# First version of a five-engine, hand-synchronised kernel for the conv attention, token self-attention and top-2 expert block, with a three-slot PSUM ring shared across image-pipelined loops

A Trainium2 kernel in raw Bass, reviewed for correctness before it was run.

## The reference

~~~python
import numpy as np
import jax
import jax.numpy as jnp
def _softmax(x, axis=-1):
    return jax.nn.softmax(x, axis=axis)
def _gelu(x):
    return jax.nn.gelu(x, approximate=True)
def _silu(x):
    return jax.nn.silu(x)
def _sigmoid(x):
    return jax.nn.sigmoid(x)
def _layernorm(x, axis=-1, eps=1e-05):
    m = jnp.mean(x, axis=axis, keepdims=True)
    v = jnp.var(x, axis=axis, keepdims=True)
    return (x - m) / jnp.sqrt(v + eps)
def _scatter_add(tgt, idx, src, axis=0):
    return tgt.at[idx].add(src)
def _segment_sum(src, seg, n):
    return jax.ops.segment_sum(src, seg, n)
kernel_name = 'mk_conv_attn_hybrid_d2_conv_nchw128_r2_78ef41'
def setup_inputs(seed: int=0):
    np.random.seed(seed)
    _w = jnp.asarray
    def _rec_inputs():
        import jax
        import jax.numpy as jnp
        _gk = jax.random.key(seed)
        x = -0.0005207 + 1.001 * jax.random.normal(jax.random.fold_in(_gk, 1), (4, 64, 32, 32), jnp.float32)
        return x
    x = _rec_inputs()
    def _L0_conv_setup():
        import jax, jax.numpy as jnp
        import numpy as np
        B, C, H, W = (4, 64, 32, 32)
        MEDIA_C = 32
        key = jax.random.key(seed)
        ks = jax.random.split(key, 5)
        return {'x': jax.random.normal(ks[0], (B, C, H, W), dtype=jnp.float32), 'wq': jax.random.normal(ks[1], (MEDIA_C, C), dtype=jnp.float32) * (1.0 / np.sqrt(C)), 'wk': jax.random.normal(ks[2], (MEDIA_C, C), dtype=jnp.float32) * (1.0 / np.sqrt(C)), 'wv': jax.random.normal(ks[3], (MEDIA_C, C), dtype=jnp.float32) * (1.0 / np.sqrt(C)), 'wo': jax.random.normal(ks[4], (C, MEDIA_C), dtype=jnp.float32) * (1.0 / np.sqrt(MEDIA_C))}
    _L0_conv_all = _L0_conv_setup()
    _L0_conv_in = {k: v for k, v in _L0_conv_all.items() if k in ('wq', 'wk', 'wv', 'wo')}
    del _L0_conv_all
    def _L1_attn_setup():
        import jax, jax.numpy as jnp
        import numpy as np
        key = jax.random.key(seed)
        inputs = jax.random.normal(key, (4, 2048, 64), dtype=jnp.float32)
        return {'inputs': inputs}
    _L1_attn_all = _L1_attn_setup()
    _L1_attn_in = {k: v for k, v in _L1_attn_all.items() if k in ()}
    del _L1_attn_all
    def _L1_ffn_setup():
        import jax, jax.numpy as jnp
        import numpy as np
        B, N, D, C, E, K = (8, 4096, 64, 64, 8, 2)
        key = jax.random.key(seed)
        k0, k1, k2 = jax.random.split(key, 3)
        x = jax.random.normal(k0, (B, N, D), dtype=jnp.float32)
        router_w = jax.random.normal(k1, (D, E), dtype=jnp.float32) * 0.05
        router_b = jnp.zeros((E,), dtype=jnp.float32)
        expert_w = jax.random.normal(k2, (E, D, C), dtype=jnp.float32) * (1.0 / np.sqrt(D))
        expert_b = jnp.zeros((E, C), dtype=jnp.float32)
        return {'x': x, 'router_w': router_w, 'router_b': router_b, 'expert_w': expert_w, 'expert_b': expert_b}
    _L1_ffn_all = _L1_ffn_setup()
    _L1_ffn_in = {k: v for k, v in _L1_ffn_all.items() if k in ('router_w', 'router_b', 'expert_w', 'expert_b')}
    del _L1_ffn_all
    return {'x': x, 'L0_conv_wq': _L0_conv_in['wq'], 'L0_conv_wk': _L0_conv_in['wk'], 'L0_conv_wv': _L0_conv_in['wv'], 'L0_conv_wo': _L0_conv_in['wo'], 'L1_ffn_router_w': _L1_ffn_in['router_w'], 'L1_ffn_router_b': _L1_ffn_in['router_b'], 'L1_ffn_expert_w': _L1_ffn_in['expert_w'], 'L1_ffn_expert_b': _L1_ffn_in['expert_b']}
def reference(x, L0_conv_wq, L0_conv_wk, L0_conv_wv, L0_conv_wo, L1_ffn_router_w, L1_ffn_router_b, L1_ffn_expert_w, L1_ffn_expert_b):
    import jax
    import jax.numpy as jnp
    def _L0_conv_ref(x, wq, wk, wv, wo):
        import jax, jax.numpy as jnp
        import numpy as np
        B, C, H, W = (4, 64, 32, 32)
        MEDIA_C = 32
        b, c, h, w = x.shape
        n = h * w
        xf = x.reshape(b, c, n)
        q = jnp.einsum('mc,bcn->bmn', wq, xf)
        k = jnp.einsum('mc,bcn->bmn', wk, xf)
        v = jnp.einsum('mc,bcn->bmn', wv, xf)
        att = jnp.einsum('bmi,bmj->bij', k, q)
        att = jax.nn.softmax(att, axis=2)
        agg = jnp.einsum('bij,bmj->bmi', att, v)
        out = x + jnp.einsum('cm,bmn->bcn', wo, agg).reshape(b, c, h, w)
        return out
    def _L1_attn_ref(inputs):
        import jax, jax.numpy as jnp
        import numpy as np
        scores = jnp.einsum('bqd,bkd->bqk', inputs, inputs)
        weights = jax.nn.softmax(scores, axis=-1)
        out = jnp.einsum('bqk,bkd->bqd', weights, inputs)
        return out
    def _L1_ffn_ref(x, router_w, router_b, expert_w, expert_b):
        import jax, jax.numpy as jnp
        import numpy as np
        B, N, D, C, E, K = (8, 4096, 64, 64, 8, 2)
        router_probs = jax.nn.softmax(x @ router_w + router_b, axis=-1)
        top_p, top_i = jax.lax.top_k(router_probs, K)
        top_p = top_p / jnp.sum(top_p, axis=-1, keepdims=True)
        expert_out = jnp.einsum('bnd,edc->bnec', x, expert_w) + expert_b
        gathered = jnp.take_along_axis(expert_out, top_i[..., None], axis=2)
        return jnp.einsum('bnk,bnkc->bnc', top_p, gathered)
    def _gn(v, G=32, eps=1e-05):
        B_, C_, H_, W_ = v.shape
        g = v.reshape(B_, G, C_ // G, H_, W_)
        m = jnp.mean(g, axis=(2, 3, 4), keepdims=True)
        s = jnp.var(g, axis=(2, 3, 4), keepdims=True)
        return ((g - m) / jnp.sqrt(s + eps)).reshape(v.shape)
    def _ln_c(v, eps=1e-06):
        m = jnp.mean(v, axis=1, keepdims=True)
        s = jnp.var(v, axis=1, keepdims=True)
        return (v - m) / jnp.sqrt(s + eps)
    def _ln_t(v, eps=1e-05):
        m = jnp.mean(v, axis=-1, keepdims=True)
        s = jnp.var(v, axis=-1, keepdims=True)
        return (v - m) / jnp.sqrt(s + eps)
    def _to_tokens(v):
        B_, C_, H_, W_ = v.shape
        return v.reshape(B_, C_, H_ * W_).transpose(0, 2, 1)
    def _from_tokens(t, like):
        B_, C_, H_, W_ = like.shape
        return t.transpose(0, 2, 1).reshape(B_, C_, H_, W_)
    x = _L0_conv_ref(x, L0_conv_wq, L0_conv_wk, L0_conv_wv, L0_conv_wo)
    t = _to_tokens(x)
    t = t + _L1_attn_ref(_ln_t(t))
    t = t + _L1_ffn_ref(_ln_t(t), L1_ffn_router_w, L1_ffn_router_b, L1_ffn_expert_w, L1_ffn_expert_b)
    x = _from_tokens(t, x)
    return x
_drawn_inputs = setup_inputs
def setup_inputs(seed=0):
    import zlib
    import numpy as np
    out = dict(_drawn_inputs(seed))
    spreads = {'L1_ffn_router_b': (0.0, 0.1), 'L1_ffn_expert_b': (0.0, 0.274)}
    factors = {}
    for name, (base, spread) in spreads.items():
        noise = np.random.default_rng([zlib.crc32(name.encode()), seed]).standard_normal(out[name].shape)
        drawn = base * np.exp(spread * noise) if base else spread * noise
        out[name] = jnp.asarray(drawn.astype(out[name].dtype))
    for name, factor in factors.items():
        out[name] = (out[name] * factor).astype(out[name].dtype)
    return out
~~~

## The kernel

A first version; none has passed the check yet.

The kernel runs the whole block for four images in raw Bass. Each engine has its own program, and image i+1's first attention overlaps image i's second attention and expert stage. Every PSUM intermediate except the sums in `acc1` and `acc2` passes through a three-slot ring whose order is fixed by the lists `FIRST`, `BODY` and `LAST`, from which fill counts and release waits are derived. Precision is kept by splitting operands into a rounded float32r (or fp16) part and a remainder stacked on the partitions. The first softmax subtracts its row maximum through two extra contraction rows, and the second uses a constant shift because the normalised tokens bound the scores.

~~~python
from contextlib import ExitStack
import concourse.bass as bass
from concourse import mybir
ALU = mybir.AluOpType
ACT = mybir.ActivationFunctionType
AX = mybir.AxisListType
F32 = mybir.dt.float32
F32R = mybir.dt.float32r
F16 = mybir.dt.float16
P = 128
B, C, N, M, E = 4, 64, 1024, 32, 8
CHUNK = 512
T = N // P
EPS = 1e-5
ONE = M
ROW = 3 * M
SHIFT = float(C) / 2
LOWEST = -3.0e38
RING = 3
MX_AT = [[0], [1], [2, 3], [4], [5], [6], [7], []]
FIRST = ["w3", "wo", "q", "k", "vx"] + [f"mx{i}" for i in range(T)] + ["mrow"] + [f"st{j}" for j in range(T)] + ["po"]
BODY = ["q", "k", "vx", "uT"]
LAST = ["uT"]
for j in range(T):
    BODY += [f"s{j}"] + [f"mx{i}" for i in MX_AT[j]] + ["yT-"] * (j == 3)
    LAST += [f"s{j}"] + ["yT-"] * (j == 3)
BODY += ["mrow"]
for j in range(T):
    BODY += [f"st{j}"] + {0: ["oT"], 3: ["wT"], 5: ["rt"], 6: ["e0"], 7: ["e1"]}.get(j, [])
BODY += ["e2", "po", "gT", "e3"]
LAST += ["oT", "wT", "rt", "e0", "gT", "e1", "e2", "e3", "yT"]
assert len(BODY) % RING == 0
def col(tile):
    return (tile % 2) * CHUNK + (tile // 2) * P
def build(nc, x, wq, wk, wv, wo, rw, rb, ew, eb, out):
    ctx = ExitStack()
    with ctx:
        def sb(name, shape, dt=F32):
            return ctx.enter_context(nc.sbuf_tensor(name, shape, dt))
        def sem(name):
            return ctx.enter_context(nc.semaphore(name))
        ident = sb("ident", [P, P])
        ident_h = sb("ident_h", [P, P], F16)
        ident_r = sb("ident_r", [P, P], F32R)
        minus_half = sb("minus_half", [P, T])
        shift = sb("shift", [P, 1])
        ramp = sb("ramp", [P, T, E])
        w3 = sb("w3", [ROW, 2, C])
        wo4 = sb("wo4", [C, 4, M])
        w1 = sb("w1", [P, 2, 3, M], F32R)
        w2 = sb("w2", [P, 2, 3, M], F32R)
        vx1 = sb("vx1", [P, M + C], F32R)
        vx2 = sb("vx2", [P, M + C], F32R)
        wo_blk = sb("wo_blk", [P, 2, C + 1])
        e_in = sb("e_in", [P, E, C])
        e1 = sb("e1", [P, E * C], F32R)
        e2 = sb("e2", [P, E * C], F32R)
        r_in = sb("r_in", [P, E])
        r1 = sb("r1", [P, E], F32R)
        r2 = sb("r2", [P, E], F32R)
        rb_all = sb("rb_all", [P, E])
        eb_in = sb("eb_in", [T * E, C])
        eb_blk = sb("eb_blk", [T * E, T, C])
        tile_mask = sb("tile_mask", [T * E, T])
        xin = sb("xin", [P, B + 1, N])
        xst = sb("xst", [P, N], F32R)
        qst = sb("qst", [P, N], F32R)
        kst = sb("kst", [P, N], F32R)
        val = sb("val", [P, T, C])
        xt = sb("xt", [P, T, C])
        rowmax = sb("rowmax", [P, T])
        nmax = sb("nmax", [P, T, ROW + 2], F32R)
        nmax_f = sb("nmax_f", [P, T])
        prob1 = sb("prob1", [P, 2, N])
        prob2 = sb("prob2", [P, 2, N])
        agg = sb("agg", [P, CHUNK])
        rinv1 = sb("rinv1", [P, T])
        tok1 = sb("tok1", [P, T, C])
        tdiv = sb("tdiv", [P, T, C])
        stats1 = sb("stats1", [P, T, 6])
        sm1 = sb("sm1", [P, 6, T])
        u = sb("u", [P, T, C])
        uhl = sb("uhl", [P, T, 3, C], F16)
        zst = sb("zst", [P, N], F16)
        zsw = sb("zsw", [P, N], F16)
        rsum2 = sb("rsum2", [P, T])
        rinv2 = sb("rinv2", [P, T])
        att2 = sb("att2", [P, CHUNK])
        tok2 = sb("tok2", [P, T, C])
        odiv = sb("odiv", [P, T, C])
        stats2 = sb("stats2", [P, T, 6])
        sm2 = sb("sm2", [P, 6, T])
        wdup = sb("wdup", [P, T, 2, C])
        wst = sb("wst", [P, N], F32R)
        lg = sb("lg", [P, T, E])
        lg2 = sb("lg2", [P, T, E])
        cand = sb("cand", [P, T, E])
        pick1 = sb("pick1", [P, T, E])
        pick2 = sb("pick2", [P, T, E])
        gm = sb("gm", [P, 8, T])
        gate = sb("gate", [P, 2 * T, E])
        gate_t = sb("gate_t", [T * E, P])
        prod = sb("prod", [P, 2, 2, E, C])
        half = sb("half", [P, 2, E // 2, C])
        quart = sb("quart", [P, 2, E // 4, C])
        ysum = sb("ysum", [P, T, C])
        ybias = sb("ybias", [P, T, C])
        yres = sb("yres", [P, T, C])
        y = sb("y", [P, T, C])
        ob = sb("ob", [P, CHUNK])
        ring = ctx.enter_context(nc.psum_tensor("ring", [P, RING, 2, CHUNK], F32))
        acc1 = ctx.enter_context(nc.psum_tensor("acc1", [P, CHUNK], F32))
        acc2 = ctx.enter_context(nc.psum_tensor("acc2", [P, CHUNK], F32))
        s_fill = sem("ring_filled")
        s_const = sem("const_ready")
        s_pool = sem("pool_step")
        s_shift = sem("shift_ready")
        s_w3 = sem("w3_loaded")
        s_wol = sem("wo_loaded")
        s_ew = sem("experts_loaded")
        s_x = [sem(f"x_loaded{b}") for b in range(B)]
        s_wr1 = sem("weights_rounded")
        s_wts = sem("weights_split")
        s_wblk = sem("wo_blk_ready")
        s_er = sem("experts_rounded")
        s_es = sem("experts_split")
        s_xr = sem("x_rounded")
        s_xs = sem("x_split")
        s_qkr = sem("qk_rounded")
        s_qks = sem("qk_split")
        s_vx = sem("v_and_x_ready")
        s_mx = sem("rowmax_ready")
        s_nm = sem("negmax_split")
        s_mrow = sem("maxrow_ready")
        s_p1 = sem("probs1_ready")
        s_av1 = sem("agg_summed")
        s_agg = sem("agg_ready")
        s_po = sem("projection_read")
        s_t1 = sem("tok1_step")
        s_tk1 = sem("tok1_ready")
        s_ln1 = sem("ln1_step")
        s_ve1 = sem("var1_ready")
        s_rs1 = sem("rstd1_ready")
        s_un = sem("u_step")
        s_u = sem("uhl_ready")
        s_z = sem("z_ready")
        s_p2 = sem("probs2_ready")
        s_av2 = sem("att2_summed")
        s_att2 = sem("att2_ready")
        s_oT = sem("att2_read")
        s_t2 = sem("rinv2_ready")
        s_tk2 = sem("tok2_ready")
        s_ln2 = sem("ln2_step")
        s_ve2 = sem("var2_ready")
        s_rs2 = sem("rstd2_ready")
        s_w = sem("w_ready")
        s_wr = sem("w_rounded")
        s_ws = sem("w_split")
        s_lg = sem("logits_ready")
        s_top = sem("top2_step")
        s_gap = sem("logit_gap_ready")
        s_eg = sem("gap_exp_ready")
        s_gs = sem("gates_step")
        s_gate = sem("gates_ready")
        s_gt = sem("gates_transposed")
        s_gb = sem("expert_bias_summed")
        s_gbs = sem("ybias_ready")
        s_prod = sem("prods_ready")
        s_half = sem("prods_used")
        s_tree = sem("tree_step")
        s_y = sem("y_ready")
        s_ob = sem("out_ready")
        s_out = sem("out_stored")
        RELEASE = {"w3": (s_wts, 3, 3), "wo": (s_wblk, 2, 2), "q": (s_qks, 2, 1), "k": (s_qks, 2, 2), "vx": (s_vx, 2, 2),
                   "mrow": (s_mrow, 1, 1), "po": (s_po, 1, 1), "uT": (s_z, 2, 2), "oT": (s_oT, 1, 1),
                   "wT": (s_ws, 1, 1), "rt": (s_lg, 1, 1), "gT": (s_gt, 1, 1), "yT": (s_ob, 1, 2), "yT-": (s_ob, 1, 2)}
        RELEASE.update({f"mx{i}": (s_mx, T, i + 1) for i in range(T)})
        RELEASE.update({f"st{j}": (s_p1, T, j + 1) for j in range(T)})
        RELEASE.update({f"s{j}": (s_p2, T, j + 1) for j in range(T)})
        RELEASE.update({f"e{g}": (s_prod, T // 2, g + 1) for g in range(T // 2)})
        NEXT = {"q", "k", "vx", "mrow", "po"} | {f"mx{i}" for i in range(T)} | {f"st{j}" for j in range(T)}
        def release(name, part, i):
            s, per, at = RELEASE[name]
            image = i + (part == "body" and name in NEXT) - (name == "yT-")
            return s, image * per + at
        def place(part, name, i):
            if part == "first":
                idx = FIRST.index(name)
                return idx % RING, idx, (FIRST[idx - RING], "first", 0) if idx >= RING else None
            if part == "body":
                idx = BODY.index(name)
                before = (BODY[idx - RING], "body", i if idx >= RING else i - 1)
                return (len(FIRST) + idx) % RING, len(FIRST) + i * len(BODY) + idx, before
            idx = LAST.index(name)
            before = (LAST[idx - RING], "last", B - 1) if idx >= RING else (BODY[idx - RING], "body", B - 2)
            return (len(FIRST) + idx) % RING, len(FIRST) + (B - 1) * len(BODY) + idx, before
        class Steps:
            def __init__(self, engine, s, per_image, b):
                self.engine, self.s, self.per, self.base, self.n = engine, s, per_image, b * per_image, 0
            def then(self, instruction):
                self.n += 1
                instruction.then_inc(self.s, 1)
                self.engine.wait_ge(self.s, self.base + self.n)
            def end(self):
                assert self.n == self.per, (self.n, self.per)
        block = ctx.enter_context(nc.Block())
        @block.sync
        def _(sp):
            for h in range(2):
                sp.dma_start(xin[h * C:(h + 1) * C, 0, :], x[0].rearrange("c h w -> c (h w)")).then_inc(s_x[0], 16)
                for n, w in enumerate((wq, wk, wv)):
                    sp.dma_start(w3[n * M:(n + 1) * M, h, :], w).then_inc(s_w3, 16)
            sp.wait_ge(s_const, 1)
            for h in range(2):
                sp.dma_start(wo4[:, 2 * h, :], wo).then_inc(s_wol, 16)
            for b in range(1, B):
                for h in range(2):
                    sp.dma_start(xin[h * C:(h + 1) * C, b, :], x[b].rearrange("c h w -> c (h w)")).then_inc(s_x[b], 16)
            for h in range(2):
                sp.dma_start(e_in[h * C:(h + 1) * C, :, :], ew.rearrange("e d c -> d e c")).then_inc(s_ew, 16)
                sp.dma_start(r_in[h * C:(h + 1) * C, :], rw).then_inc(s_ew, 16)
            sp.dma_start(rb_all[:, :], rb.rearrange("(a e) -> a e", a=1).to_broadcast([P, E])).then_inc(s_ew, 16)
            for t in range(T):
                sp.dma_start(eb_in[t * E:(t + 1) * E, :], eb).then_inc(s_ew, 16)
            def store(b, image):
                sp.wait_ge(s_ob, b + 2)
                for h in range(2):
                    sp.dma_start(image[:, h * CHUNK:(h + 1) * CHUNK], ob[h * C:(h + 1) * C, :]).then_inc(s_out, 16)
            flat = out.rearrange("b c h w -> (b c) (h w)")
            with sp.Fori(0, B - 1) as i:
                store(i, flat[bass.ds(i * C, C), :])
            store(B - 1, flat[(B - 1) * C:B * C, :])
            sp.wait_ge(s_out, 2 * 16 * B)
        @block.gpsimd
        def _(pool):
            pool.memset(wo4[:, :, :], 0.0).then_inc(s_const, 1)
            pool.memset(ident[:, :], 0.0).then_inc(s_pool, 1)
            pool.wait_ge(s_pool, 1)
            pool.affine_select(out=ident[:, :], in_=ident[:, :], compare_op=ALU.not_equal, fill=1.0, base=0,
                               pattern=[[-1, P]], channel_multiplier=1).then_inc(s_const, 1)
            pool.memset(nmax[:, :, :].bitcast(F32), 0.0)
            pool.memset(val[:, :, M + 1:C], 0.0)
            pool.memset(val[:, :, ONE:ONE + 1], 1.0).then_inc(s_const, 1)
            pool.memset(wo_blk[:, :, :], 0.0).then_inc(s_const, 1)
            pool.memset(minus_half[:, :], -0.5)
            pool.memset(y[:, :, :], 0.0)
            pool.memset(gate[:, T:2 * T, :], 0.0)
            pool.memset(xin[:, B, :], 0.0)
            for e in range(E):
                last = pool.memset(ramp[:, :, e:e + 1], float(E - e))
            pool.memset(tile_mask[:, :], 1.0).then_inc(s_pool, 1)
            pool.wait_ge(s_pool, 2)
            pool.affine_select(out=tile_mask[:, :], in_=tile_mask[:, :], compare_op=ALU.is_ge, fill=0.0, base=0,
                               pattern=[[-E, T]], channel_multiplier=1).then_inc(s_pool, 1)
            pool.wait_ge(s_pool, 3)
            pool.affine_select(out=tile_mask[:, :], in_=tile_mask[:, :], compare_op=ALU.is_ge, fill=0.0, base=E - 1,
                               pattern=[[E, T]], channel_multiplier=-1).then_inc(s_const, 1)
            def rstd(b, s_ve, s_rs, sm):
                pool.wait_ge(s_ve, b + 1)
                pool.tensor_tensor(sm[:, 3, :], sm[:, 2, :], minus_half[:, :], ALU.pow).then_inc(s_rs, 1)
            def sum_experts(b):
                tree = Steps(pool, s_tree, 2 * (T // 2) + 1, b)
                for g in range(T // 2):
                    if g == 3 and b is not B - 1:
                        rstd(b + 1, s_ve1, s_rs1, sm1)
                    pool.wait_ge(s_prod, (T // 2) * b + g + 1)
                    p = prod[:, g % 2]
                    pool.tensor_tensor(half[:, :, :, :], p[:, :, 0:4, :], p[:, :, 4:8, :], ALU.add).then_inc(s_half, 1)
                    pool.wait_ge(s_half, (T // 2) * b + g + 1)
                    tree.then(pool.tensor_tensor(quart[:, :, :, :], half[:, :, 0:2, :], half[:, :, 2:4, :], ALU.add))
                    tree.then(pool.tensor_tensor(ysum[:, 2 * g:2 * g + 2, :], quart[:, :, 0, :], quart[:, :, 1, :], ALU.add))
                tree.then(pool.tensor_tensor(yres[:, :, :], ysum[:, :, :], tok2[:, :, :], ALU.add))
                tree.end()
                pool.wait_ge(s_gbs, b + 1)
                pool.tensor_tensor(y[:, :, :], yres[:, :, :], ybias[:, :, :], ALU.add).then_inc(s_y, 1)
            rstd(0, s_ve1, s_rs1, sm1)
            with pool.Fori(0, B - 1) as i:
                rstd(i, s_ve2, s_rs2, sm2)
                sum_experts(i)
            rstd(B - 1, s_ve2, s_rs2, sm2)
            sum_experts(B - 1)
        @block.tensor
        def _(pe):
            def take(part, name, i):
                k, _, before = place(part, name, i)
                if before:
                    pe.wait_ge(*release(*before))
                return ring[:, k]
            def flat(buf):
                return buf.rearrange("p a n -> p (a n)")
            def project(part, i, b):
                for which, name in ((0, "q"), (1, "k")):
                    buf = take(part, name, i)
                    if which == 0:
                        pe.wait_ge(s_xs, b + 1)
                    for h in range(2):
                        rows = xst[:, h * CHUNK:(h + 1) * CHUNK]
                        pe.matmul(buf[0:ROW, h, :], w1[:, which].rearrange("p r m -> p (r m)"), rows, start=True, stop=False)
                        mm = pe.matmul(buf[0:ROW, h, :], w2[:, which].rearrange("p r m -> p (r m)"), rows, start=False, stop=True)
                    mm.then_inc(s_fill, 1)
                buf = take(part, "vx", i)
                for tile in range(T):
                    toks = xst[:, col(tile):col(tile) + P]
                    o = (tile % 4) * (M + C)
                    pe.matmul(buf[:, tile // 4, o:o + M + C], toks, vx1[:, :], start=True, stop=False)
                    mm = pe.matmul(buf[:, tile // 4, o:o + M + C], toks, vx2[:, :], start=False, stop=True)
                mm.then_inc(s_fill, 1)
            def max_scores(part, i, b, tile):
                buf = take(part, f"mx{tile}", i)
                if tile == 0:
                    pe.wait_ge(s_qks, 2 * (b + 1))
                for h in range(2):
                    mm = pe.matmul(buf[:, h, :], kst[0:ROW, col(tile):col(tile) + P], qst[0:ROW, h * CHUNK:(h + 1) * CHUNK],
                                   start=True, stop=True)
                mm.then_inc(s_fill, 1)
            def max_row(part, i, b):
                buf = take(part, "mrow", i)
                pe.wait_ge(s_nm, 2 * (b + 1))
                for tile in range(T):
                    c = col(tile)
                    mm = pe.matmul(flat(buf)[0:ROW + 2, c:c + P], nmax[:, tile, :], ident_r[:, :], start=True, stop=True)
                mm.then_inc(s_fill, 1)
            def scores1(part, i, b, j):
                buf = take(part, f"st{j}", i)
                if j == 0:
                    pe.wait_ge(s_mrow, b + 1)
                for h in range(2):
                    mm = pe.matmul(buf[:, h, :], qst[0:ROW + 2, col(j):col(j) + P], kst[0:ROW + 2, h * CHUNK:(h + 1) * CHUNK],
                                   start=True, stop=True)
                mm.then_inc(s_fill, 1)
            def weigh(acc, stationary, prob, j, s_p, s_sum, b):
                pe.wait_ge(s_p, T * b + j + 1)
                for h in range(2):
                    mm = pe.matmul(acc[h * C:(h + 1) * C, :], stationary[:, j, :], prob[:, j % 2, h * CHUNK:(h + 1) * CHUNK],
                                   start=(j == 0), stop=(j == T - 1))
                if j == T - 1:
                    mm.then_inc(s_sum, 1)
            def project_out(part, i, b):
                buf = take(part, "po", i)
                pe.wait_ge(s_agg, b + 1)
                for t in range(4):
                    o = (t % 2) * 2 * (C + 1)
                    mm = pe.matmul(buf[:, t // 2, o:o + 2 * (C + 1)], agg[:, t * P:(t + 1) * P],
                                   wo_blk[:, :, :].rearrange("p h c -> p (h c)"), start=True, stop=True)
                mm.then_inc(s_fill, 1)
            def u_transposed(part, i, b):
                buf = take(part, "uT", i)
                pe.wait_ge(s_u, b + 1)
                for which in range(2):
                    half_buf = buf[:, which, :].bitcast(F16)
                    for tile in range(T):
                        c = col(tile)
                        mm = pe.transpose(half_buf[:, c:c + P], uhl[:, tile, which:which + 2, :].rearrange("p a c -> p (a c)"),
                                          ident_h[:, :])
                mm.then_inc(s_fill, 1)
            def scores2(part, i, b, j):
                buf = take(part, f"s{j}", i)
                if j == 0:
                    pe.wait_ge(s_z, 2 * (b + 1))
                z = zst[:, col(j):col(j) + P]
                for h in range(2):
                    pe.matmul(buf[:, h, :], z, zst[:, h * CHUNK:(h + 1) * CHUNK], start=True, stop=False)
                    mm = pe.matmul(buf[:, h, :], z, zsw[:, h * CHUNK:(h + 1) * CHUNK], start=False, stop=True)
                mm.then_inc(s_fill, 1)
            y_flat = y[:, :, :].rearrange("p t c -> p (t c)")
            def back_transposed(part, i, name, src, s_src, value):
                buf = take(part, name, i)
                pe.wait_ge(s_src, value)
                for t in range(4):
                    mm = pe.transpose(buf[:, 0, t * P:(t + 1) * P], src[:, t * P:(t + 1) * P], ident[:, :])
                mm.then_inc(s_fill, 1)
            def w_transposed(part, i, b):
                buf = take(part, "wT", i)
                pe.wait_ge(s_w, b + 1)
                for tile in range(T):
                    c = col(tile)
                    mm = pe.transpose(flat(buf)[:, c:c + P], wdup[:, tile].rearrange("p a c -> p (a c)"), ident[:, :])
                mm.then_inc(s_fill, 1)
            def route(part, i, b):
                buf = take(part, "rt", i)
                pe.wait_ge(s_ws, b + 1)
                for tile in range(T):
                    toks = wst[:, col(tile):col(tile) + P]
                    pe.matmul(buf[:, 0, tile * E:(tile + 1) * E], toks, r1[:, :], start=True, stop=False)
                    mm = pe.matmul(buf[:, 0, tile * E:(tile + 1) * E], toks, r2[:, :], start=False, stop=True)
                mm.then_inc(s_fill, 1)
            def experts(part, i, b, g):
                buf = take(part, f"e{g}", i)
                for h in range(2):
                    toks = wst[:, col(2 * g + h):col(2 * g + h) + P]
                    pe.matmul(buf[:, h, :], toks, e1[:, :], start=True, stop=False)
                    mm = pe.matmul(buf[:, h, :], toks, e2[:, :], start=False, stop=True)
                mm.then_inc(s_fill, 1)
            def gates_transposed(part, i, b):
                buf = take(part, "gT", i)
                pe.wait_ge(s_gate, b + 1)
                pe.transpose(buf[:, 0, 0:P], gate[:, :, :].rearrange("p t e -> p (t e)"), ident[:, :]).then_inc(s_fill, 1)
            def expert_bias(b):
                pe.wait_ge(s_gt, b + 1)
                pe.matmul(acc2[:, :], gate_t[:, :], eb_blk[:, :, :].rearrange("p t c -> p (t c)"),
                          start=True, stop=True).then_inc(s_gb, 1)
            buf = take("first", "w3", 0)
            pe.wait_ge(s_const, 2)
            pe.wait_ge(s_w3, 6 * 16)
            pe.transpose(buf[:, 0, 0:ROW], w3[:, :, :].rearrange("p a c -> p (a c)"), ident[0:ROW, 0:ROW]).then_inc(s_fill, 1)
            buf = take("first", "wo", 0)
            pe.wait_ge(s_wol, 2 * 16)
            pe.transpose(buf[:, 0, 0:C], wo4[:, :, :].rearrange("p a m -> p (a m)"), ident[0:C, 0:C]).then_inc(s_fill, 1)
            pe.wait_ge(s_wts, 3)
            project("first", 0, 0)
            for tile in range(T):
                max_scores("first", 0, 0, tile)
            max_row("first", 0, 0)
            for j in range(T):
                scores1("first", 0, 0, j)
                if j:
                    weigh(acc1, val, prob1, j - 1, s_p1, s_av1, 0)
            weigh(acc1, val, prob1, T - 1, s_p1, s_av1, 0)
            pe.wait_ge(s_wblk, 2)
            project_out("first", 0, 0)
            pe.wait_ge(s_es, 3)
            for name in FIRST[-RING:]:
                pe.wait_ge(*release(name, "first", 0))
            with pe.Fori(0, B - 1) as i:
                project("body", i, i + 1)
                u_transposed("body", i, i)
                for j in range(T):
                    scores2("body", i, i, j)
                    if j == 1:
                        pe.wait_ge(s_gbs, i)
                    if j:
                        weigh(acc2, u, prob2, j - 1, s_p2, s_av2, i)
                    for tile in MX_AT[j]:
                        max_scores("body", i, i + 1, tile)
                    if j == 3:
                        back_transposed("body", i, "yT-", y_flat, s_y, i)
                max_row("body", i, i + 1)
                weigh(acc2, u, prob2, T - 1, s_p2, s_av2, i)
                for j in range(T):
                    scores1("body", i, i + 1, j)
                    if j:
                        weigh(acc1, val, prob1, j - 1, s_p1, s_av1, i + 1)
                    if j == 0:
                        back_transposed("body", i, "oT", att2, s_att2, i + 1)
                    if j == 3:
                        w_transposed("body", i, i)
                    if j == 5:
                        route("body", i, i)
                    if j == 6:
                        experts("body", i, i, 0)
                    if j == 7:
                        experts("body", i, i, 1)
                weigh(acc1, val, prob1, T - 1, s_p1, s_av1, i + 1)
                experts("body", i, i, 2)
                project_out("body", i, i + 1)
                gates_transposed("body", i, i)
                experts("body", i, i, 3)
                expert_bias(i)
            b = B - 1
            u_transposed("last", b, b)
            for j in range(T):
                scores2("last", b, b, j)
                if j == 1:
                    pe.wait_ge(s_gbs, b)
                if j:
                    weigh(acc2, u, prob2, j - 1, s_p2, s_av2, b)
                if j == 3:
                    back_transposed("last", b, "yT-", y_flat, s_y, b)
            weigh(acc2, u, prob2, T - 1, s_p2, s_av2, b)
            back_transposed("last", b, "oT", att2, s_att2, b + 1)
            w_transposed("last", b, b)
            route("last", b, b)
            experts("last", b, b, 0)
            gates_transposed("last", b, b)
            experts("last", b, b, 1)
            expert_bias(b)
            experts("last", b, b, 2)
            experts("last", b, b, 3)
            back_transposed("last", b, "yT", y_flat, s_y, b + 1)
        @block.scalar
        def _(act):
            def filled(part, name, i):
                k, n, _ = place(part, name, i)
                act.wait_ge(s_fill, n + 1)
                return ring[:, k]
            def flat(buf):
                return buf.rearrange("p a n -> p (a n)")
            def round_x(slot):
                act.activation(xst[:, :], slot, ACT.Copy).then_inc(s_xr, 1)
            def round_qk(part, i):
                act.activation(qst[0:ROW, :], flat(filled(part, "q", i))[0:ROW, :], ACT.Copy).then_inc(s_qkr, 1)
                act.activation(kst[0:ROW, :], flat(filled(part, "k", i))[0:ROW, :], ACT.Copy).then_inc(s_qkr, 1)
            def values(part, i, b):
                buf = filled(part, "vx", i)
                b4 = buf[:, :, 0:4 * (M + C)].rearrange("p a (t c) -> p a t c", c=M + C)
                act.activation(val[:, :, 0:M].rearrange("p (a t) c -> p a t c", a=2), b4[:, :, :, 0:M],
                               ACT.Copy).then_inc(s_vx, 1)
                act.wait_ge(s_tk1, b)
                act.activation(xt[:, :, :].rearrange("p (a t) c -> p a t c", a=2), b4[:, :, :, M:M + C],
                               ACT.Copy).then_inc(s_vx, 1)
            def max_row(part, i):
                buf = filled(part, "mrow", i)
                act.activation(kst[ROW:ROW + 2, :], flat(buf)[ROW:ROW + 2, :], ACT.Copy).then_inc(s_mrow, 1)
            def exp1(part, i, j):
                act.activation(prob1[:, j % 2, :], flat(filled(part, f"st{j}", i)), ACT.Exp).then_inc(s_p1, 1)
            def exp2(part, i, j):
                act.activation(prob2[:, j % 2, :], flat(filled(part, f"s{j}", i)), ACT.Exp, bias=shift[:, :],
                               accum_out=rsum2[:, j:j + 1]).then_inc(s_p2, 1)
            def copy_sums(dst, src, s_sum, b, s_ready):
                act.wait_ge(s_sum, b + 1)
                act.activation(dst, src, ACT.Copy).then_inc(s_ready, 1)
            def stack_swapped(part, i):
                buf = filled(part, "uT", i)
                act.activation(zsw[:, :], buf[:, 1, :].bitcast(F16), ACT.Copy).then_inc(s_z, 1)
            def round_w(part, i):
                act.activation(wst[:, :], flat(filled(part, "wT", i)), ACT.Copy).then_inc(s_wr, 1)
            def gap_exp(b):
                act.wait_ge(s_gap, b + 1)
                act.activation(gm[:, 5, :], gm[:, 4, :], ACT.Exp).then_inc(s_eg, 1)
            def copy_gates(part, i):
                buf = filled(part, "gT", i)
                act.activation(gate_t[:, :], buf[0:T * E, 0, 0:P], ACT.Copy).then_inc(s_gt, 1)
            def result(part, name, i):
                buf = filled(part, name, i)
                act.activation(ob[:, :], buf[:, 0, :], ACT.Copy).then_inc(s_ob, 1)
            act.wait_ge(s_x[0], 32)
            round_x(xin[:, 0, :])
            buf = filled("first", "w3", 0)
            for r in range(3):
                act.activation(w1[:, :, r, :], buf[:, 0, 0:2 * M].rearrange("p (a m) -> p a m", a=2), ACT.Copy).then_inc(s_wr1, 1)
            act.activation(vx1[:, 0:M], buf[:, 0, 2 * M:3 * M], ACT.Copy).then_inc(s_wr1, 1)
            round_qk("first", 0)
            values("first", 0, 0)
            act.wait_ge(s_x[1], 32)
            round_x(xin[:, 1, :])
            act.wait_ge(s_ew, (5 + T) * 16)
            act.activation(e1[:, :], e_in[:, :, :].rearrange("p e c -> p (e c)"), ACT.Copy).then_inc(s_er, 1)
            act.activation(r1[:, :], r_in[:, :], ACT.Copy).then_inc(s_er, 1)
            max_row("first", 0)
            for j in range(T):
                exp1("first", 0, j)
            copy_sums(agg[:, :], acc1[:, :], s_av1, 0, s_agg)
            for b in range(2, B):
                act.wait_ge(s_x[b], 32)
            with act.Fori(0, B - 1) as i:
                round_qk("body", i)
                values("body", i, i + 1)
                stack_swapped("body", i)
                for j in range(T):
                    exp2("body", i, j)
                    if j == 4:
                        result("body", "yT-", i)
                    if j == 5:
                        round_x(xin[:, bass.ds(i + 2, 1), :].rearrange("p a n -> p (a n)"))
                max_row("body", i)
                copy_sums(att2[:, :], acc2[:, :], s_av2, i, s_att2)
                for j in range(T):
                    exp1("body", i, j)
                    if j == 3:
                        round_w("body", i)
                    if j == 6:
                        gap_exp(i)
                copy_sums(agg[:, :], acc1[:, :], s_av1, i + 1, s_agg)
                copy_gates("body", i)
                copy_sums(ybias[:, :, :].rearrange("p t c -> p (t c)"), acc2[:, :], s_gb, i, s_gbs)
                act.wait_ge(s_out, 2 * 16 * i)
            b = B - 1
            stack_swapped("last", b)
            for j in range(T):
                exp2("last", b, j)
                if j == 4:
                    result("last", "yT-", b)
            copy_sums(att2[:, :], acc2[:, :], s_av2, b, s_att2)
            round_w("last", b)
            gap_exp(b)
            copy_gates("last", b)
            copy_sums(ybias[:, :, :].rearrange("p t c -> p (t c)"), acc2[:, :], s_gb, b, s_gbs)
            act.wait_ge(s_out, 2 * 16 * b)
            result("last", "yT", b)
        @block.vector
        def _(dve):
            def filled(part, name, i):
                k, n, _ = place(part, name, i)
                dve.wait_ge(s_fill, n + 1)
                return ring[:, k]
            def flat(buf):
                return buf.rearrange("p a n -> p (a n)")
            def wide(a, n):
                return a.unsqueeze(2).to_broadcast([P, T, n])
            def split_x(b, slot):
                dve.wait_ge(s_xr, b + 1)
                lo = xst[C:P, :]
                dve.tensor_tensor(lo, slot, lo.bitcast(F32), ALU.subtract).then_inc(s_xs, 1)
            def split_q(part, i, b):
                buf = filled(part, "q", i)
                dve.wait_ge(s_qkr, 2 * b + 1)
                lo = qst[M:2 * M, :]
                dve.tensor_tensor(lo, flat(buf)[M:2 * M, :], lo.bitcast(F32), ALU.subtract).then_inc(s_qks, 1)
            def split_k(part, i, b):
                buf = filled(part, "k", i)
                dve.wait_ge(s_qkr, 2 * b + 2)
                lo = kst[2 * M:3 * M, :]
                dve.tensor_tensor(lo, flat(buf)[2 * M:3 * M, :], lo.bitcast(F32), ALU.subtract).then_inc(s_qks, 1)
            def row_max(part, i, tile):
                dve.tensor_reduce(rowmax[:, tile:tile + 1], flat(filled(part, f"mx{tile}", i)), AX.X, ALU.max).then_inc(s_mx, 1)
            def negate_max(b):
                dve.wait_ge(s_mx, T * (b + 1))
                hi = nmax[:, :, ROW:ROW + 1]
                rm = rowmax[:, :].unsqueeze(2)
                dve.tensor_scalar(hi, rm, -1.0, None, ALU.mult).then_inc(s_nm, 1)
                dve.wait_ge(s_nm, 2 * b + 1)
                dve.scalar_tensor_tensor(out=nmax[:, :, ROW + 1:ROW + 2], in0=rm, scalar=-1.0, in1=hi.bitcast(F32),
                                         op0=ALU.mult, op1=ALU.subtract).then_inc(s_nm, 1)
            def tokens1(part, i, b):
                buf = filled(part, "po", i)
                po = buf[:, :, 0:4 * (C + 1)].rearrange("p a (t c) -> p a t c", c=C + 1)
                r4 = rinv1[:, :].rearrange("p (a t) -> p a t", a=2).unsqueeze(3)
                dve.reciprocal(r4, po[:, :, :, C:C + 1]).then_inc(s_t1, 1)
                dve.wait_ge(s_t1, b + 1)
                dve.tensor_tensor(tdiv[:, :, :].rearrange("p (a t) c -> p a t c", a=2), po[:, :, :, 0:C],
                                  r4.to_broadcast([P, 2, 4, C]), ALU.mult).then_inc(s_po, 1)
                dve.wait_ge(s_po, b + 1)
                dve.wait_ge(s_vx, 2 * b + 2)
                dve.tensor_tensor(tok1[:, :, :], tdiv[:, :, :], xt[:, :, :], ALU.add).then_inc(s_tk1, 1)
            def norm_stats(tok, s_tok, stats, sm, s_ln, s_ve, b):
                dve.wait_ge(s_tok, b + 1)
                ln = Steps(dve, s_ln, 4, b)
                for tile in range(T):
                    last = dve.bn_stats(stats[:, tile, :], tok[:, tile, :])
                ln.then(last)
                mean_e, var_e, mean_o, var_o = (stats[:, :, k] for k in (1, 2, 4, 5))
                dve.tensor_tensor(sm[:, 0, :], mean_e, mean_o, ALU.subtract)
                dve.tensor_tensor(sm[:, 1, :], mean_e, mean_o, ALU.add)
                ln.then(dve.tensor_tensor(sm[:, 4, :], var_e, var_o, ALU.add))
                dve.tensor_scalar(sm[:, 1, :], sm[:, 1, :], -0.5, None, ALU.mult)
                ln.then(dve.scalar_tensor_tensor(out=sm[:, 5, :], in0=sm[:, 0, :], scalar=C / 4.0, in1=sm[:, 0, :],
                                                 op0=ALU.mult, op1=ALU.mult))
                ln.then(dve.tensor_tensor(sm[:, 4, :], sm[:, 4, :], sm[:, 5, :], ALU.add))
                ln.end()
                dve.tensor_scalar(sm[:, 2, :], sm[:, 4, :], 1.0 / C, EPS, ALU.mult, ALU.add).then_inc(s_ve, 1)
            def normalize1(b):
                dve.wait_ge(s_rs1, b + 1)
                for tile in range(T):
                    last = dve.tensor_scalar(u[:, tile, :], tok1[:, tile, :], sm1[:, 1, tile:tile + 1], sm1[:, 3, tile:tile + 1],
                                             ALU.add, ALU.mult)
                un = Steps(dve, s_un, 2, b)
                un.then(last)
                dve.tensor_copy(uhl[:, :, 0, :], u[:, :, :])
                un.then(dve.tensor_copy(uhl[:, :, 2, :], u[:, :, :]))
                un.end()
                dve.tensor_tensor(uhl[:, :, 1, :], u[:, :, :], uhl[:, :, 2, :], ALU.subtract).then_inc(s_u, 1)
            def stack_u(part, i):
                buf = filled(part, "uT", i)
                dve.tensor_copy(zst[:, :], buf[:, 0, :].bitcast(F16)).then_inc(s_z, 1)
            def tokens2(part, i, b):
                dve.wait_ge(s_p2, T * (b + 1))
                dve.reciprocal(rinv2[:, :], rsum2[:, :]).then_inc(s_t2, 1)
                buf = filled(part, "oT", i)
                dve.wait_ge(s_t2, b + 1)
                dve.tensor_tensor(odiv[:, :, :], buf[:, 0, :].rearrange("p (t c) -> p t c", c=C), wide(rinv2[:, :], C),
                                  ALU.mult).then_inc(s_oT, 1)
                dve.wait_ge(s_oT, b + 1)
                dve.tensor_tensor(tok2[:, :, :], odiv[:, :, :], tok1[:, :, :], ALU.add).then_inc(s_tk2, 1)
            def normalize2(b):
                dve.wait_ge(s_rs2, b + 1)
                for tile in range(T):
                    last = dve.tensor_scalar(wdup[:, tile, :, :], tok2[:, tile, :].unsqueeze(1).to_broadcast([P, 2, C]),
                                             sm2[:, 1, tile:tile + 1], sm2[:, 3, tile:tile + 1], ALU.add, ALU.mult)
                last.then_inc(s_w, 1)
            def split_w(part, i, b):
                buf = filled(part, "wT", i)
                dve.wait_ge(s_wr, b + 1)
                lo = wst[C:P, :]
                dve.tensor_tensor(lo, flat(buf)[C:P, :], lo.bitcast(F32), ALU.subtract).then_inc(s_ws, 1)
            def top2(part, i, b):
                buf = filled(part, "rt", i)
                dve.tensor_tensor(lg[:, :, :], buf[:, 0, 0:T * E].rearrange("p (t e) -> p t e", e=E),
                                  rb_all[:, :].unsqueeze(1).to_broadcast([P, T, E]), ALU.add).then_inc(s_lg, 1)
                dve.wait_ge(s_lg, b + 1)
                top = Steps(dve, s_top, 13, b)
                src = lg
                for n, pick in enumerate((pick1, pick2)):
                    top.then(dve.tensor_reduce(gm[:, 2 * n, :], src[:, :, :], AX.X, ALU.max))
                    top.then(dve.tensor_tensor(cand[:, :, :], src[:, :, :], wide(gm[:, 2 * n, :], E), ALU.is_equal))
                    top.then(dve.tensor_tensor(cand[:, :, :], cand[:, :, :], ramp[:, :, :], ALU.mult))
                    top.then(dve.tensor_reduce(gm[:, 2 * n + 1, :], cand[:, :, :], AX.X, ALU.max))
                    top.then(dve.tensor_tensor(pick[:, :, :], cand[:, :, :], wide(gm[:, 2 * n + 1, :], E), ALU.is_equal))
                    if n == 0:
                        top.then(dve.scalar_tensor_tensor(out=lg2[:, :, :], in0=pick1[:, :, :], scalar=LOWEST, in1=lg[:, :, :],
                                                          op0=ALU.mult, op1=ALU.add))
                        src = lg2
                    if n == 1:
                        dve.tensor_tensor(gm[:, 4, :], gm[:, 2, :], gm[:, 0, :], ALU.subtract).then_inc(s_gap, 1)
                dve.wait_ge(s_eg, b + 1)
                top.then(dve.tensor_scalar(gm[:, 6, :], gm[:, 5, :], 1.0, None, ALU.add))
                top.then(dve.reciprocal(gm[:, 6, :], gm[:, 6, :]))
                top.end()
                gt = Steps(dve, s_gs, 2, b)
                dve.tensor_tensor(pick1[:, :, :], pick1[:, :, :], wide(gm[:, 6, :], E), ALU.mult)
                gt.then(dve.tensor_tensor(gm[:, 7, :], gm[:, 5, :], gm[:, 6, :], ALU.mult))
                gt.then(dve.tensor_tensor(pick2[:, :, :], pick2[:, :, :], wide(gm[:, 7, :], E), ALU.mult))
                gt.end()
                dve.tensor_tensor(gate[:, 0:T, :], pick1[:, :, :], pick2[:, :, :], ALU.add).then_inc(s_gate, 1)
            def weigh_experts(part, i, b, g):
                buf = filled(part, f"e{g}", i)
                if g == 0:
                    dve.wait_ge(s_gate, b + 1)
                if g >= 2:
                    dve.wait_ge(s_half, (T // 2) * b + g - 1)
                gates = gate[:, 2 * g:2 * g + 2, :].rearrange("p t e -> p (t e)").unsqueeze(2).to_broadcast([P, 2 * E, C])
                dve.tensor_tensor(prod[:, g % 2].rearrange("p t e c -> p (t e) c"),
                                  flat(buf).rearrange("p (x c) -> p x c", c=C), gates, ALU.mult).then_inc(s_prod, 1)
            dve.wait_ge(s_const, 2)
            dve.tensor_copy(ident_r[:, :], ident[:, :])
            dve.tensor_tensor(vx1[:, M:M + C], ident[:, 0:C], ident[:, C:P], ALU.add).then_inc(s_wts, 1)
            dve.memset(qst[ROW:ROW + 2, :].bitcast(F32), 1.0)
            dve.memset(shift[:, :], -SHIFT).then_inc(s_shift, 1)
            split_x(0, xin[C:P, 0, :])
            buf = filled("first", "w3", 0)
            dve.wait_ge(s_wr1, 4)
            dve.tensor_tensor(w2[:, :, :, :], buf[:, 0, 0:2 * M].rearrange("p (a m) -> p a m", a=2).unsqueeze(2)
                              .to_broadcast([P, 2, 3, M]), w1[:, :, :, :].bitcast(F32), ALU.subtract).then_inc(s_wts, 1)
            dve.memset(vx2[:, M:M + C].bitcast(F32), 0.0)
            dve.tensor_tensor(vx2[:, 0:M], buf[:, 0, 2 * M:3 * M], vx1[:, 0:M].bitcast(F32), ALU.subtract).then_inc(s_wts, 1)
            buf = filled("first", "wo", 0)
            dve.wait_ge(s_const, 4)
            for h in range(2):
                dve.memset(wo_blk[h * C + ONE:h * C + ONE + 1, h, C:C + 1], 1.0)
                dve.tensor_copy(wo_blk[h * C:(h + 1) * C, h, 0:C], buf[h * C:(h + 1) * C, 0, 0:C]).then_inc(s_wblk, 1)
            dve.tensor_copy(ident_h[:, :], ident[:, :])
            split_q("first", 0, 0)
            split_k("first", 0, 0)
            for tile in range(T):
                row_max("first", 0, tile)
            negate_max(0)
            dve.wait_ge(s_fill, FIRST.index("vx") + 1)
            split_x(1, xin[C:P, 1, :])
            dve.wait_ge(s_er, 2)
            dve.tensor_tensor(e2[:, :], e_in[:, :, :].rearrange("p e c -> p (e c)"), e1[:, :].bitcast(F32),
                              ALU.subtract).then_inc(s_es, 1)
            dve.tensor_tensor(r2[:, :], r_in[:, :], r1[:, :].bitcast(F32), ALU.subtract).then_inc(s_es, 1)
            dve.wait_ge(s_const, 5)
            dve.tensor_tensor(eb_blk[:, :, :], eb_in[:, :].unsqueeze(1).to_broadcast([T * E, T, C]),
                              tile_mask[:, :].unsqueeze(2).to_broadcast([T * E, T, C]), ALU.mult).then_inc(s_es, 1)
            tokens1("first", 0, 0)
            norm_stats(tok1, s_tk1, stats1, sm1, s_ln1, s_ve1, 0)
            normalize1(0)
            with dve.Fori(0, B - 1) as i:
                split_q("body", i, i + 1)
                split_k("body", i, i + 1)
                stack_u("body", i)
                for tile in range(T):
                    row_max("body", i, tile)
                    if tile == 5:
                        split_x(i + 2, xin[C:P, bass.ds(i + 2, 1), :].rearrange("p a n -> p (a n)"))
                negate_max(i + 1)
                tokens2("body", i, i)
                norm_stats(tok2, s_tk2, stats2, sm2, s_ln2, s_ve2, i)
                normalize2(i)
                split_w("body", i, i)
                top2("body", i, i)
                for g in range(3):
                    weigh_experts("body", i, i, g)
                tokens1("body", i, i + 1)
                norm_stats(tok1, s_tk1, stats1, sm1, s_ln1, s_ve1, i + 1)
                weigh_experts("body", i, i, 3)
                normalize1(i + 1)
            b = B - 1
            stack_u("last", b)
            tokens2("last", b, b)
            norm_stats(tok2, s_tk2, stats2, sm2, s_ln2, s_ve2, b)
            normalize2(b)
            split_w("last", b, b)
            top2("last", b, b)
            for g in range(T // 2):
                weigh_experts("last", b, b, g)
_INS = ["x", "L0_conv_wq", "L0_conv_wk", "L0_conv_wv", "L0_conv_wo", "L1_ffn_router_w", "L1_ffn_router_b",
        "L1_ffn_expert_w", "L1_ffn_expert_b"]
def kernel(**inputs):
    import numpy as _np
    import concourse.bacc as _bacc
    from concourse import mybir as _mybir
    from concourse.bass_utils import run_bass_kernel_spmd as _run
    nc = _bacc.Bacc("TRN2", target_bir_lowering=False, num_devices=1)
    arrays, args = {}, []
    for name in _INS:
        a = _np.ascontiguousarray(inputs[name])
        arrays[f"in_{name}"] = a
        args.append(nc.dram_tensor(f"in_{name}", a.shape, _mybir.dt.from_np(a.dtype), kind="ExternalInput").ap())
    shape = inputs["x"].shape
    args.append(nc.dram_tensor("out_0", shape, _mybir.dt.float32, kind="ExternalOutput").ap())
    build(nc, *args)
    return _run(nc, [arrays], core_ids=[0]).results[0]["out_0"]
~~~

## The check

The check is the build for the chip, then a run in the instruction-level simulator with its race detector on. The run must end, and the outputs must be finite and agree with the reference within bounds. The ways it can end:

A. it passes
B. a data race: two accesses to the same memory (SBUF, PSUM or DRAM) that nothing orders, a PSUM bank conflict among them
C. a semaphore race: a wait that different increments can meet, or an increment or clear that is not ordered with a wait and can change what the wait sees
D. deadlock or hang: instructions wait on each other for ever, whether the build finds the cycle, the simulator stops, or the run times out
E. NaN or inf turns up in an output or on the way
F. wrong values: finite, but they differ from the reference by more than the check allows
G. a read of memory that was never written or still holds another tile's data, or an access out of bounds
H. the build refuses the kernel: no space, an operand or instruction that the hardware rules do not allow, or a check of the builder such as low-precision accumulation
I. the chip stops the program with an error

## The review, before the run

**Ring arithmetic.** `FIRST` has 23 entries, `BODY` 39 and `LAST` 19. Since 39 % 3 = 0, a body name keeps its slot on every trip.
- PE issue order matches the lists, including `yT-` after `mx4`, `oT` after `st0`, and `e2, po, gT, e3`.
- On trip 0 the first three body waits are `po` ≥ 1, `gT` ≥ 0 and `e3` ≥ 0. The true predecessors st6, st7 and po are covered by `for name in FIRST[-RING:]`.
- `yT-` releases at (i-1)+2 = i+1, which is what `s_ob` holds after trip i.
- Slots with two readers release on the later one. For q, k and wT, DVE waits for ACT. For uT, both engines increment `s_z`, and ACT cannot run an image ahead because `scores2` needs both counts.

**Deadlock.** Tightest points:
- DVE stops after row_max 5 for `round_x`, which follows exp2(5). s5 needs only `yT-`, which ACT releases after exp2(4). s7 needs mx6, which follows the split. No cycle.
- `gap_exp` sits between exp1(6) and exp1(7). rt and st6 are issued earlier, and st7 needs only `s_lg`. No cycle.
- Pool takes rstd(i+1) before product 3, and DVE runs `norm_stats` before `weigh_experts(3)`. Orders agree.
- `Steps` totals are 4, 2, 13, 2 and 9, and all match their calls.

**Reuse in flight.**
- prob1/prob2: score j is filled after `weigh(j-2)`, so two buffers suffice.
- acc1: the next start waits for exp1(0), which follows the `agg` copy on ACT.
- acc2: `expert_bias` waits `s_gt`, which follows the att2 copy. The next image waits `s_gbs`.
- prod: `s_half` guards g=2 and g=3. g=0 of the next image follows `s_rs2`, which Pool raises after its previous sum.
- tok2: Pool's `yres` read precedes `s_y`. PE waits on that at `yT-`, before the `oT` fill that DVE needs.
- ob: the trip ends with `act.wait_ge(s_out, 2 * 16 * i)`, and only one store is in flight.
- xst: ACT rewrites it only after vx is filled.
- xin[:, B]: Pool's memset reaches ACT and PE through `s_const` 5 and `s_es` 3.

**DMA semaphores.** `s_w3` 96, `s_ew` 13·16 = 208, `s_x` 32 each. Every wait takes the full total of the DMAs issued so far.

**PSUM.** Six ring banks plus two accumulators make eight. `weigh` keeps two groups open in one bank, on partitions 0–63 and 64–127. The Trainium skill (PSUM — Partial Sum Buffer) makes clearing per bank and quadrant, so they are independent. ACT and DVE read uT from different banks.

**Uninitialised reads.** val columns 32–63, nmax, gate's upper half, wo4's empty blocks, qst rows 96–97 and y are all filled before use. po reads exactly 2·130 columns per bank.

**Layout.** `col(tile)` maps tile 2t+h to token h·512+t·128. This agrees with the transposes of att2 and y, with `po`, and with the store. `prob2` is symmetric, so using it as keys by queries is right.

**Numerics.**
- Self-score is about 64, so exp(64-32) is finite.
- hi/lo keeps three of four float32r terms in the first scores and all four fp16 terms in the second.
- Variance merges with C/4·d², correct if `bn_stats` returns count times variance.
- Top-2 breaks ties by lowest index, as `top_k` does.

**Least trusted.** The float32r operands filled through a float32 view: `pool.memset(nmax[:, :, :].bitcast(F32), 0.0)`, `dve.memset(qst[ROW:ROW + 2, :].bitcast(F32), 1.0)` and the vx2 memset. Elsewhere the code copies carefully into float32r, as with `ident_r`. If the build demands that every writer of such an operand round, these are refused. The values 0 and 1 need no rounding, so results are unaffected. Pool's `ALU.pow` tensor_tensor and the positional `tensor_reduce` arguments are further builder risks. No ordering fault was found.

Chances: A 0.52, B 0.07, C 0.03, D 0.04, E 0.02, F 0.08, G 0.02, H 0.21, I 0.01.

Forecast: A

## The result

The version passed the check.

## Why

The version passed, so the build accepted every operand, and the race detector and the value comparison found nothing. What keeps each risky place right is read from the code. Each slip below is not run.

**The ring.** The lists hold 23, 39 and 19 names, and 39 is a multiple of three. A body name therefore keeps one slot on every trip, and `assert len(BODY) % RING == 0` guards that. The order in which PE issues fills equals the lists, so `act.wait_ge(s_fill, n + 1)` means the intended fill.

On trip 0 the first body fill, q, waits for `s_po` to reach 1. PE issues in order, and `po` itself waited for `s_agg`, which ACT raises after all eight `exp1` calls. That already frees all three slots left by `FIRST`. The loop over `FIRST[-RING:]` repeats the protection.

**The delayed output.** `yT-` carries the previous image, and `- (name == "yT-")` lowers its release to i + 1, the value `s_ob` has after trip i. Without that term, s5 in trip i would wait for i + 2. ACT could supply that only from the next trip's `yT-`, which PE issues after s5: a deadlock.

**The x refill.** In the body, DVE calls `split_x` after `row_max` 5 and waits there for ACT's `round_x`, which follows `exp2` 5.
- s5 needs `yT-` released, and PE issues mx5 before s5, which needs `row_max` 4. Both come earlier.
- A split placed before `row_max` 0 would stop PE at s2, whose slot mx0 holds. ACT would never reach `exp2` 5.

**Accumulators.** `acc1` and `acc2` each keep two open groups in one bank, on partitions 0–63 and 64–127. The Trainium skill (PSUM — Partial Sum Buffer) clears written-bits per bank and 32-partition quadrant, so neither start clears the other. Two groups open at once in one quadrant of a bank, each with its own start, would lose partial sums. Reuse of `acc2` is ordered by `pe.wait_ge(s_gbs, i)` and by `s_gt`, which ACT raises after the `att2` copy.

**Two readers of one slot.** For q, k and wT, DVE waits for ACT's rounding. For uT, ACT reads bank 1 and DVE reads bank 0.

**The output buffer.** `act.wait_ge(s_out, 2 * 16 * i)` ends each trip. At that point at most i images of two DMAs can have been issued, so the wait demands the full total. SP stores image b only at `s_ob` b + 2, which skips the zero result of trip 0.

**Pool's products.** `s_half` guards both halves of `prod` for g = 2 and g = 3. For g = 0 of the next image, DVE has passed `s_rs2`, which Pool raises after its previous sum.

**Numerics.**
- The first scores keep hi·hi, lo·hi and hi·lo.
- The row maximum enters through rows 96 and 97 as two parts.
- The second scores keep all four fp16 terms.
- The fixed shift of 32 is safe because a token's score with itself is close to 64 and bounds the others. No exponent exceeds about 32, and every row sum holds one term of that size.

**What the evidence does not settle.** A single pass does not show how much margin the values have, nor which waits are redundant. The float32 memsets through `bitcast(F32)` into float32r tensors were accepted. Why the builder accepts them is not shown.

## On a chip

The pass leaves open the chip's own arithmetic: the Trainium skill (ScalarE: Activation LUTs) reports `exp` off by up to 165 ULP as measured on inputs from 1 to 2, and nothing shown covers Pool's `ALU.pow` or float32r rounding on silicon. The VectorE hang over two SBUF inputs in different quadrants looks avoided by the code, since `split_x` takes `xin[C:P]` with `xst[C:P]`, both from partition 64, and the other VectorE instructions with two SBUF tensor inputs start both at partition 0; no chip run is shown.

## The review in hindsight

The forecast was right. The step that decided it was the ring count: list lengths, the constant slot per name, and the release values on trip 0 and for `yT-`, followed by tracing the `split_x` and `gap_exp` waits to show that neither closes a cycle.

The place it trusted least, the float32 memsets into float32r operands, turned out to be accepted. Giving H 0.21 was a fair price for a builder rule that no line of the kernel could settle.

Crediting `FIRST[-RING:]` with covering trip 0 was right, though q's wait on `s_po` together with `project_out`'s wait on `s_agg` would do so too. Two small gaps remain. On the second softmax it checks only that exp(64-32) is finite. The other half, that no row sum can vanish, needs the remark that every row contains its own score.

It also leaves out how DVE's reads of `rb_all` and `eb_in` are ordered. They are safe: ACT waits for `(5 + T) * 16` on `s_ew` before raising `s_er`, and DVE waits for `s_er`.

## What to carry to other kernels

Where a rotating buffer is shared by several engines, write out the issue order, check that the loop body's length is a multiple of the ring, and evaluate each release value on the first trip, in the steady loop and in the tail. An entry that lags by one image needs its own offset worked out with numbers. Before placing a cross-engine wait inside a loop, list which slots are taken over by the fills that must happen before the awaited signal can come, and confirm that the waiting engine has already released those it holds. When two accumulation groups that each set start are open at once in a PSUM bank, check that they lie in different 32-partition quadrants.
